# A change to a kernel

A Trainium2 kernel in raw Bass. Each change is traced through the code before it is run; then its result is given, and at the end why.

## The inputs

From the reference program:

~~~python
kernel_name = 'mk_perceiver_d1_seqx_r2_6412f3'
~~~

The reference program's inputs, by name, type and shape:

~~~text
x: float32 [1, 512, 1024]
ctx_512: float32 [1, 8192, 256]
L0_xattn_Wq: float32 [1024, 1024]
L0_xattn_Wkv_expand: float32 [2048, 256]
L0_xattn_Wout: float32 [1024, 1024]
L0_attn_w_gate: float32 [5632, 1024]
L0_attn_norm_gate: float32 [1024]
L0_attn_w_down: float32 [1024, 2816]
L0_attn_norm_down: float32 [2816]
L0_ffn_rms_weight: float32 [1024]
L0_ffn_router_w: float32 [1024, 8]
L0_ffn_w_gate: float32 [8, 1024, 512]
L0_ffn_w_up: float32 [8, 1024, 512]
L0_ffn_w_down: float32 [8, 512, 1024]
L0_ffn_sw_gate: float32 [1024, 512]
L0_ffn_sw_up: float32 [1024, 512]
L0_ffn_sw_down: float32 [512, 1024]
~~~

## The kernel

This version passes the check below. Parts that the changes do not touch are left out, as marked.

~~~python
from contextlib import ExitStack
import concourse.bass as bass
from concourse import mybir
P = 128
TOK, DM, LAT = 512, 1024, 256
NT = TOK // P
KD = DM // P
KL = LAT // P
NH, HD = 16, 64
NPAIR = NH // 2
FB, KB = 2816, 22
GC, GW = 11, 256
NE, FE, KE = 8, 512, 4
# ... lines 14 to 20 stand in the diff
GATHER = (XT_TILES - BLK0) * P
# ... lines 22 to 28 stand in the diff
HBLK = [(3, 0), (2, 512), (0, 896), (1, 1024)]
SOFF = dict(HBLK)
# ... lines 31 to 36 stand in the diff
def program(nc, x, ctxT, wv, wqk, wo, wbit, n_gate, n_down, n_rms, wrt, wmoe, out, rows_dram):
    es = ExitStack()
    with es:
# ... lines 40 to 44 left out
        class Region:
            def __init__(self, at):
                self.at = at
            def __call__(self, name, shape, dt):
# ... lines 49 to 51 left out
                t = nc.alloc_sbuf_tensor_at(name, shape, dt, offset=self.at)
                self.at += (n + 31) // 32 * 32
                assert self.at <= nc.sbuf_usable_end, (name, self.at)
                return t
        keep = Region(base)
# ... lines 57 to 63 stand in the diff
        CST = keep("CST", [P, 4], f32)
        BN = keep("BN", [P, NT, 2, 6], f32)
        MV = keep("MV", [P, NT, 2], f32)
        SM = keep("SM", [P, 128], f32)
        ACCW = keep("ACCW", [P, NABS], f32)
        IOTA8 = keep("IOTA8", [P, 8], f32)
        CNT = keep("CNT", [1, 32], i32)
        SLOT = keep("SLOT", [P, 2, NT], i32)
        RT = keep("RT", [P, 512], f32)
# ... lines 73 to 77 left out
        AMAX = keep("AMAX", [P, GC, NT], f32)
# ... lines 79 to 87 left out
        LG = RT[:, 64:96].rearrange("p (a b) -> p a b", b=8)
        M8 = RT[:, 96:128].rearrange("p (a b) -> p a b", b=8)
        I8F = RT[:, 128:160].rearrange("p (a b) -> p a b", b=8)
        CTF = RT[:, 160:192]
        NEF = RT[:, 192:200]
        AT = RT[:, 200:232].rearrange("p (a b) -> p a b", b=8)
        SLM = RT[:, 232:296].rearrange("p (k t e) -> p k t e", k=2, t=NT)
# ... lines 95 to 98 left out
        XTH = a("XTH", [P, KD, TOK], f32r)
        XTL = a("XTL", [P, KD, TOK], f32r)
        CTH = a("CTH", [P, KL, TOK], f32r)
        CTL = a("CTL", [P, KL, TOK], f32r)
        OTH = a("OTH", [P, KD, TOK], f32r)
        OTL = a("OTL", [P, KD, TOK], f32r)
        WQH = a("WQH", [P, KD + KL, P], f32r)
        WQL = a("WQL", [P, KD + KL, P], f32r)
        QH = a("QH", [P, TOK], f32r)
# ... lines 108 to 115 stand in the diff
        PR = [a(f"PR{h}", [P, STRIP], f32) for h in range(2)]
        RA = [a(f"RA{j}", [P, RAW], f32) for j in range(5)]
        CTX = nc.alloc_sbuf_tensor_at("CTX", [P, KL, TOK], f32, offset=V.manual_sbuf_range[0])
        WVH = nc.alloc_sbuf_tensor_at("WVH", [P, KL, DM], f32r, offset=OTH.manual_sbuf_range[0])
        WVL = nc.alloc_sbuf_tensor_at("WVL", [P, KL, DM], f32r, offset=OTL.manual_sbuf_range[0])
        XN = [nc.alloc_sbuf_tensor_at(f"XN{h}", [P, DM], f32, offset=PR[h].manual_sbuf_range[0]) for h in range(2)]
        w = Region(XTH.manual_sbuf_range[0])
# ... lines 123 to 127 left out
        TD = b("TD", [P, KB, DM], bf16)
        HQ = b("HQ", [P, FB], bf16)
        HQT = [b(f"HQT{s}", [P, KB, P], bf16) for s in range(2)]
        HB = b("HB", [P, NT, FB], f32)
# ... lines 132 to 148 left out
        b.at = max(b.at, c.at)
# ... lines 150 to 165 left out
        BK = [es.enter_context(nc.psum_tensor(f"BK{i}", [P, 1536 if i in (0, 3) else 512], f32))
              for i in (0, 3, 6, 7)]
        STR = BK[0:2]
        bank = [BK[i // 3][:, i % 3 * 512:i % 3 * 512 + 512] if i < 6 else BK[i - 4][:, :] for i in range(8)]
        S = {}
        def s(name):
            if name not in S:
                S[name] = sem(name)
            return S[name]
# ... lines 175 to 181 stand in the diff
                  "rnd", "tern1", "tern", "g_pe", "silu", "h", "hq", "ht_pe", "hqt", "d_pe", "x3",
                  "h3", "h3t_pe", "h3t", "lg_pe", "top", "e1", "pos_pe", "cnt", "slots", "scat", "zero_in", "zero",
                  "dself",
                  "slots_m", "zn", "rows", "y_all", "m_hi", "m_lo", "e_in", "et_pe", "et_hi", "et_lo", "gate_pe", "up_pe", "esilu", "eh", "ht2_pe",
                  "ht_hi", "ht_lo", "y2_pe", "ys_a", "ys_d", "y_st", "fin_in0", "fin_in1", "fin_in2", "fin_in3", "fin", "out"):
            s(n)
        in_a = [sem(f"raw_a{j}") for j in range(5)]
        free_a = [sem(f"free_a{j}") for j in range(5)]
# ... lines 190 to 195 left out
        def three(e, dst, pairs, first, last):
            m, n = None, len(pairs)
            for i, (sh, sl, mh, ml) in enumerate(pairs):
                for j, (st, mv) in enumerate(((sh, mh), (sh, ml), (sl, mh))):
                    m = e.matmul(dst, st, mv, start=first and i == 0 and j == 0, stop=last and i == n - 1 and j == 2)
            return m
        def highs(e, dst, pairs, first=True):
# ... lines 203 to 209 left out
        class Own:
            def __init__(self, e, name):
                self.e, self.sem, self.n = e, s(name), 0
            def __call__(self, ins):
                ins.then_inc(self.sem, 1)
# ... lines 215 to 217 left out
        def col(k):
# ... lines 219 to 232 left out
        def waits(e, *pairs):
            at = [(s(n) if isinstance(n, str) else n, v if isinstance(v, int) else e.snap(v)) for n, v in pairs]
# ... lines 235 to 242 left out
        def layer_norm_stats(e):
            o = own["dve"]
            for t in range(NT):
                if veps[0] == 0:
                    e.wait_ge(s(f"x_in{t}"), 16)
                for h in range(2):
                    ins = e.bn_stats(BN[:, t, h, :], XRES[:, t, h * 512:h * 512 + 512])
# ... lines 250 to 256 left out
            e.scalar_tensor_tensor(out=col(1), in0=MV[:, :, 0:1].rearrange("p a b -> p (a b)"), scalar=-1.0,
                                   in1=col(0), op0=ALU.mult, op1=ALU.mult).then_inc(s("ln"), 1)
        def tile_stats(e, t, eps):
            o = own["dve"]
            for h in range(2):
                ins = e.bn_stats(BN[:, t, h, :], XRES[:, t, h * 512:h * 512 + 512])
# ... lines 263 to 266 left out
            o(e.tensor_scalar(col(2)[:, one], MV[:, t, 1:2], 1e-5, eps, ALU.add, ALU.mult))
            o(e.tensor_tensor(col(2)[:, one], col(2)[:, one], MV[:, t, 1:2], ALU.add))
        @blk.sync
        def _(e):
            e.dma_start(CTX[:, :, :], ctxT).then_inc(s("ctx_in"), 16)
            e.dma_start(RA[0][:, :], wv).then_inc(in_a[0], 16)
            for t in range(NT):
                e.dma_start(XRES[:, t, :], x[t * P:t * P + P, :]).then_inc(s(f"x_in{t}"), 16)
            def qk_load(c):
# ... lines 276 to 300 stand in the diff
            e.dma_start(WR[:, :, :], wrt).then_inc(s("norm_in"), 16)
            def bit_load(j, chunk, waits):
                if waits is not None:
                    e.wait_ge(s("tern"), waits)
                src = wbit[chunk] if isinstance(chunk, int) else \
                    wbit[bass.ds(chunk, 1), :, :].rearrange("a p n -> p (a n)")
                e.dma_start(RB[j][:, :], src).then_inc(in_b[j], 16)
            def down_load(i):
                if not isinstance(i, int) or i:
                    e.wait_ge(s("ternd"), i)
# ... lines 311 to 322 stand in the diff
                    if j % 2:
                        down_load(k * 2 - 1 + j // 2)
            bit_load(0, 20, 17)
            bit_load(1, 21, 18)
            down_load(9)
            down_load(10)
            e.wait_ge(s("h"), 8 + 4 * GC)
            e.dma_start(NR[:, :], n_rms.partition_broadcast(P)).then_inc(s("norm_in"), 16)
            def group_loads(gi, first):
# ... lines 332 to 343 left out
            e.wait_ge(s("rows"), 1)
# ... lines 345 to 348 left out
            def tile(t):
                row, row2 = e.snap((t - NT) * P), e.snap((t - NT + 3) * P)
                waits(e, ("ys_a", t + 1), ("ys_d", t + 1), ("y_st", t * 16 + 16))
                e.dma_start(rows_dram[bass.ds(row, P), :], YS[:, :]).then_inc(s("y_st"), 16)
                e.wait_ge(s("et_pe"), t * 2 + 4)
                e.dma_start(XG[:, :], rows_dram[bass.ds(row2, P), :]).then_inc(s("e_in"), 16)
# ... lines 355 to 366 left out
            e.dma_start(rows_dram[bass.ds(row, P), :], YS[:, :]).then_inc(s("y_st"), 16)
# ... lines 368 to 374 left out
        def _(e):
            for ins in (e.memset(IDF[:, :], 0.0), e.memset(IDB[:, :], 0.0), e.memset(MASK[:, :], 0.0),
                        e.memset(TRI[:, :], 1.0), e.memset(ONEB[:, :], 1.0), e.memset(ONEF[:, :], 1.0),
                        e.memset(CST[:, :], MAGIC),
                        e.iota(I8[:, 0, :], pattern=[[1, 8]], base=0, channel_multiplier=0)):
                ins.then_inc(s("const"), 1)
            e.wait_ge(s("const"), 8)
            for m in (IDF, IDB):
# ... lines 383 to 407 stand in the diff
                e.dma_start(rows_dram[(k - BLK0) * P:(k - BLK0 + 1) * P, :], ZERO[:, :]).then_inc(s("zero"), 16)
            def norm_down(c, t, n):
                e.wait_ge(s("hst"), n + 1)
                at = bass.ds(c * GW, GW)
                e.tensor_tensor(HB[:, t, at], HB[:, t, at], ND[:, at], ALU.mult).then_inc(s("hnd"), 1)
# ... lines 413 to 426 left out
            e.sem_inc(s("rows"), 1)
# ... lines 428 to 434 left out
        def _(e):
            own["dve"] = o = Own(e, "dself")
            e.sem_inc(s("ot_lo"), 1)
# ... lines 438 to 442 left out
            e.tensor_tensor(WVL[:, :, :], r3(RA[0][:, :], 2), WVH[:, :, :].bitcast(f32), ALU.subtract)\
                .then_inc(free_a[0], 1)
            layer_norm_stats(e)
            for t in range(NT):
                e.wait_ge(s("v_pe"), 2 * t + 2)
                e.tensor_copy(V[:, t, 512:1024], bank[VB[(2 * t + 1) % 4]]).then_inc(s("v_ev1"), 1)
            for n in range(2 * NT):
                t, q = divmod(n, 2)
                e.wait_ge(s("xt_hi"), n + 1)
                e.tensor_tensor(XTL[:, 4 * q:4 * q + 4, t * P:t * P + P], r3(bank[2 + n % 4], 4),
                                XTH[:, 4 * q:4 * q + 4, t * P:t * P + P].bitcast(f32), ALU.subtract)\
                    .then_inc(s("xt_lo"), 1)
            def absum(j, column, n):
# ... lines 456 to 513 stand in the diff
            for t in range(NT):
                e.wait_ge(s("y_tile"), t + 1)
                for q in range(2):
                    v = XRES[:, t, q * 512:q * 512 + 512]
                    ins = e.tensor_tensor(v, bank[2 * t + q], v, ALU.add)
                ins.then_inc(s("x2"), 1)
                e.wait_ge(s("x2"), t + 1)
                tile_stats(e, t, 1e-8)
                o(e.scalar_tensor_tensor(out=Z[:, t, :], in0=XRES[:, t, :], scalar=col(1)[:, t:t + 1], in1=NG[:, :],
# ... lines 523 to 537 left out
            e.tensor_scalar(col(9), col(7), MC[:, 0:1], 1.0 / 127.0, ALU.mult, ALU.mult).then_inc(s("z"), 1)
# ... lines 539 to 551 left out
            def down_own(i, n):
                at = TD[:, bass.ds(2 * i, 2), :].rearrange("p a b -> p (a b)")
                e.wait_ge(s("raw_d"), i * 16 + 16)
                e.tensor_scalar(at.bitcast(i16), RD[:, :], SW[:, 1:2], None, ALU.mult).then_inc(s("rnd_o"), 1)
                e.wait_ge(s("rnd_o"), n + 1)
                e.tensor_scalar(at, at.bitcast(i16), 1.0, -1.0, ALU.min, ALU.max).then_inc(s("ternd"), 1)
            def down_clamp(i, n):
                at = TD[:, bass.ds(2 * i, 2), :].rearrange("p a b -> p (a b)")
                e.wait_ge(s("rnd_d"), n + 1)
                e.tensor_scalar(at, RD16, 1.0, -1.0, ALU.min, ALU.max).then_inc(s("ternd"), 1)
            def hidden_block(c, t, n, bank_):
                at = bass.ds(c * GW, GW)
# ... lines 564 to 602 left out
            def last_groups(t):
                for i in range(2):
                    hidden_block(9 + i, t, 36 + 2 * t + i, bank[4 * (1 - i) + t])
                    if i:
                        e.wait_ge(s("hnd"), 36 + 2 * t + 2)
                        for k in (9, 10):
                            ins = e.tensor_reduce(AMAX[:, k, t:t + 1], HB[:, t, k * GW:k * GW + GW], AX.X, ALU.max,
                                                  apply_absolute_value=True)
                        ins.then_inc(s("hmx"), 1)
            def hidden_scale(t0):
# ... lines 613 to 615 left out
                for t in range(t0, t0 + 2):
                    e.bn_aggr(MVH[:, t, :], BH[:, t, :, :].rearrange("p a b -> p (a b)"))
                    ins = e.tensor_reduce(col(11)[:, t:t + 1], AMAX[:, :, t:t + 1].rearrange("p a b -> p (a b)"), AX.X,
# ... lines 619 to 641 left out
            def second_residual(t):
                for q in range(2):
                    v = XRES[:, t, q * 512:q * 512 + 512]
                    e.wait_ge(s("d_pe"), 2 * t + q + 1)
                    ins = e.scalar_tensor_tensor(out=v, in0=bank[2 * (t % 2) + q], scalar=col(8)[:, t:t + 1], in1=v,
                                                 op0=ALU.mult, op1=ALU.add)
                ins.then_inc(s("x3"), 1)
# ... lines 649 to 655 left out
            def rows_lo(t):
                for q in range(2):
                    e.wait_ge(s("et_hi"), t * 2 + q + 1)
                    e.tensor_tensor(ETL[:, 4 * q:4 * q + 4, :], r3(bank[4 + q], 4),
                                    ETH[:, 4 * q:4 * q + 4, :].bitcast(f32), ALU.subtract).then_inc(s("et_lo"), 1)
# ... lines 661 to 669 left out
            def shared_result(t):
                e.wait_ge(s("y2_pe"), t + 2)
                for q in range(2):
                    v = XRES[:, t, q * 512:q * 512 + 512]
                    ins = e.tensor_tensor(v, bank[2 + q], v, ALU.add)
                ins.then_inc(s("ys_d"), 1)
# ... lines 676 to 722 left out
            for t in range(NT):
                ins = e.max(M8[:, t, :], LG[:, t, :])
            o(ins)
            for t in range(NT):
                ins = e.max_index(I8[:, t, :], M8[:, t, :], LG[:, t, :])
            o(ins)
            o(e.tensor_copy(I8F[:, :, :], I8[:, :, :]))
            e.tensor_tensor(E1[:, :, :], M8[:, :, 1:2], M8[:, :, 0:1], ALU.subtract).then_inc(s("top"), 1)
            for k in range(2):
                for t in range(NT):
                    ins = e.tensor_scalar(M0B[:, k, t, :], IOTA8[:, :], I8F[:, t, k:k + 1], None, ALU.is_equal)
# ... lines 734 to 752 left out
            for t in range(NT):
                ins = e.scalar_tensor_tensor(out=AT[:, t, :], in0=CTF[:, 11:19], scalar=float(P),
                                             in1=bank[7][:, 64 + 8 * t:72 + 8 * t], op0=ALU.mult, op1=ALU.add)
            o(ins)
            for k in range(2):
                ins = e.tensor_tensor(SLM[:, k, :, :], AT[:, :, :], M0B[:, k, :, :], ALU.mult)
# ... lines 759 to 801 left out
        def _(e):
# ... lines 803 to 806 left out
            e.activation(CTH[:, :, :], CTX[:, :, :], ACT.Copy).then_inc(s("ct_hi"), 1)
            e.wait_ge(in_a[0], 16)
            e.activation(WVH[:, :, :], r3(RA[0][:, :], 2), ACT.Copy).then_inc(s("wv_hi"), 1)
            def v_left(t):
                e.wait_ge(s("v_pe"), 2 * t + 1)
                e.activation(V[:, t, 0:512], bank[VB[2 * t % 4]], ACT.Copy).then_inc(s("v_ev0"), 1)
            def xt_evac(t):
                for q in range(2):
                    n = 2 * t + q
# ... lines 816 to 824 stand in the diff
            e.wait_ge(s("ln"), 1)
            normed(XN[0][:, :], 0, "xn")
            v_left(1)
            normed(XN[1][:, :], 1, "xn")
            v_left(2)
            v_left(3)
# ... lines 831 to 894 stand in the diff
            def rounded(j, use):
                e.wait_ge(in_b[j], use * 16)
                e.activation(RB16[j], RB[j][:, :], ACT.Copy, scale=SW[:, 0:1]).then_inc(s("rnd"), 1)
            def rounded_down(i):
                e.wait_ge(s("raw_d"), i * 16 + 16)
                e.activation(RD16, RD[:, :], ACT.Copy, scale=SW[:, 1:2]).then_inc(s("rnd_d"), 1)
# ... lines 901 to 911 left out
            def gate_block(n, t, bank_):
                waits(e, ("g_pe", n + 2), ("h", n + 5))
                e.activation(SG[:, t, :], bank_[:, 0:GW], ACT.Silu, scale=col(9)[:, t:t + 1]).then_inc(s("silu"), 1)
# ... lines 915 to 941 left out
            def hidden_t(t):
                for q, (k0, k1) in enumerate(HGRP):
                    e.wait_ge(s("ht_pe"), 3 * t + q + 1)
                    e.activation(HQT[t % 2][:, k0:k1, :], r3(bank[4 + q].bitcast(bf16)[:, 0:P * (k1 - k0)], k1 - k0),
                                 ACT.Copy).then_inc(s("hqt"), 1)
# ... lines 947 to 954 left out
            def router_rows(t):
                root(e, col(2)[:, t:t + 1], col(3)[:, t:t + 1])
                e.wait_ge(s("ln"), t + 2)
                e.activation(H3[:, t, :], H3[:, t, :], ACT.Copy, scale=col(5)[:, t:t + 1]).then_inc(s("h3"), 1)
# ... lines 959 to 965 left out
            for t in range(NT):
# ... lines 967 to 971 left out
                e.activation(H3T[:, 0:4, :], r3(bank[HB3[t % 2][0]], 4), ACT.Copy).then_inc(s("h3t"), 1)
            def rows_hi(t):
                for q in range(2):
                    e.wait_ge(s("et_pe"), t * 2 + q + 1)
                    e.activation(ETH[:, 4 * q:4 * q + 4, :], r3(bank[4 + q], 4), ACT.Copy).then_inc(s("et_hi"), 1)
# ... lines 977 to 979 left out
            def result(t):
                waits(e, ("y2_pe", t + 1), ("y_st", t * 16 + 16))
                e.activation(YS[:, 0:512], bank[2], ACT.Copy).then_inc(s("ys_a"), 1)
            def hidden(t):
# ... lines 984 to 986 left out
                e.activation(HTH[:, :, :], r3(bank[6], 4), ACT.Copy).then_inc(s("ht_hi"), 1)
# ... lines 988 to 1011 left out
        def _(e):
            e.sem_inc(s("g_pe"), 1)
            e.wait_ge(s("ct_lo"), 1)
            e.wait_ge(free_a[0], 1)
            for n in range(2 * NT):
                t, q = divmod(n, 2)
                if n >= 4:
                    e.wait_ge(s(f"v_ev{n % 2}"), (n - 4) // 2 + 1)
# ... lines 1020 to 1026 stand in the diff
                    n = 2 * t + q
                    if n >= 4:
                        e.wait_ge(s("xt_lo"), n - 3)
                    for k in range(4):
                        m = e.transpose(bank[2 + n % 4][:, k * P:k * P + P],
                                        XN[t % 2][:, (4 * q + k) * P:(4 * q + k + 1) * P], IDF[:, :])
                    m.then_inc(s("xt_pe"), 1)
# ... lines 1034 to 1098 stand in the diff
                                [(OTH[:, k, t * P:t * P + P], OTL[:, k, t * P:t * P + P],
                                  WOH[m % 2][:, k % 2, cs], WOL[m % 2][:, k % 2, cs]) for k in (2 * m, 2 * m + 1)],
                                m == 0, m == 3)
                if m == 3:
                    ins.then_inc(s("y_tile"), 1)
                elif m < 2 and t == NT - 1:
                    ins.then_inc(s("y_pe"), 1)
# ... lines 1106 to 1199 left out
            def tile(t, gi, rows=None):
# ... lines 1201 to 1218 left out
                def at(k, q):
# ... lines 1220 to 1242 left out
def kernel(**inputs):
# ... lines 1244 to 1254 left out
    wq_c = chunks(g["L0_xattn_Wq"].T, P).reshape(NPAIR, P, KD * P)
    wk_c = chunks(wkv[:DM].T, P).reshape(NPAIR, P, KL * P)
# ... lines 1257 to 1259 left out
    down_c = g["L0_attn_w_down"].T.reshape(GC, 2, P, DM).transpose(0, 2, 1, 3).reshape(GC, P, RAW)
    def expert(wgate, wup, wdown):
        def rows(a, k):
            return a.reshape(k, P, -1).transpose(1, 0, 2).reshape(1, P, 2 * RAW)
        return [halves(rows(wgate, KD)), halves(rows(wup, KD)), halves(rows(wdown, KE))]
    moe = expert(g["L0_ffn_sw_gate"], g["L0_ffn_sw_up"], g["L0_ffn_sw_down"])
    for k in range(NE):
        moe += expert(g["L0_ffn_w_gate"][k], g["L0_ffn_w_up"][k], g["L0_ffn_w_down"][k])
    arrays = {
# ... lines 1269 to 1275 stand in the diff
        "wrt": g["L0_ffn_router_w"].reshape(KD, P, NE).transpose(1, 0, 2),
        "wmoe": np.concatenate(moe, axis=0),
    }
    arrays = {k: np.ascontiguousarray(v) for k, v in arrays.items()}
# ... lines 1280 to 1282 left out
    out = nc.dram_tensor("out", (TOK, DM), f32, kind="ExternalOutput").ap()
    rows = nc.dram_tensor("rows", (DRAM_TILES * P, DM), f32, kind="Internal").ap()
# ... lines 1285 to 1287 left out
~~~

## The check

Each version is built for the chip and then run in the instruction-level simulator with its race detector on. The run must end, and the outputs must be finite and agree with the reference within bounds. A version can fail by a data race, a semaphore race, a deadlock, NaN or inf, wrong values, a read of memory that it has not written, or a refusal by the build. The simulator fills memory that was never written with NaN and refuses most reads of bytes that still belong to an earlier tile.

## Change 1, to the kernel above

~~~diff
--- before.py
+++ after.py
@@ -14,7 +14,7 @@
 NGRP = NE + 1
 RAW = 2048
 NABS = 2 * GC + GC
-ABSP = 4
+NPRE = 8
 MAXT = NT + (2 * TOK // P + NE - 1)
 XT_TILES = MAXT + 2
 BLK0 = NT - 1
@@ -22,7 +22,9 @@
 DRAM_TILES = MAXT + NT + 2
 HB3 = ((0, 1), (5, 6))
 VB = (6, 7, 0, 1)
-WO_SLOTS = (0, 2, 3, 4)
+WO_SLOTS = (3, 4, 0, 2)
+WO_IN = (3, 3, 10, 10)
+WQA = 6
 HGRP = ((0, 8), (8, 16), (16, 22))
 MAGIC = 12582912.0
 RSQRT0 = 1597463007
@@ -31,6 +33,7 @@
 TBLK = [(0, 0), (1, 512), (3, 896), (2, 1024)]
 TOFF = dict(TBLK)
 STRIP = 1280
+MBLK = ((384, 128, True), (768, 256, True), (1152, 128, True))
 f32, f32r, bf16 = mybir.dt.float32, mybir.dt.float32r, mybir.dt.bfloat16
 i16, i32, u32 = mybir.dt.int16, mybir.dt.int32, mybir.dt.uint32
 ALU, ACT, AX = mybir.AluOpType, mybir.ActivationFunctionType, mybir.AxisListType
@@ -57,7 +60,7 @@
         XRES = keep("XRES", [P, NT, DM], f32)
         IDF = keep("IDF", [P, P], f32)
         IDB = keep("IDB", [P, P], bf16)
-        MASK = keep("MASK", [P, P], bf16)
+        MASK = keep("MASK", [P, 2 * P], bf16)
         TRI = keep("TRI", [P, P], bf16)
         ONEB = keep("ONEB", [P, P], bf16)
         ONEF = keep("ONEF", [P, P], f32)
@@ -108,8 +111,8 @@
         QL = a("QL", [P, TOK], f32r)
         KH = a("KH", [P, TOK], f32r)
         KLo = a("KLo", [P, TOK], f32r)
-        VH = a("VH", [P, NT, P], f32r)
-        VL = a("VL", [P, NT, P], f32r)
+        VH = a("VH", [P, NT, 3, HD], f32r)
+        VL = a("VL", [P, NT, 3, HD], f32r)
         PTH = [a(f"PTH{h}", [P, STRIP], f32r) for h in range(2)]
         PTL = [a(f"PTL{h}", [P, STRIP], f32r) for h in range(2)]
         V = a("V", [P, NT, DM], f32)
@@ -175,7 +178,7 @@
         for n in ("const", "bn", "mv", "v_eps", "sqrt", "newton", "ln",
                   "x_in0", "x_in1", "x_in2", "x_in3", "ctx_in", "norm_in",
                   "xn", "xt_pe", "xt_hi", "xt_lo", "ct_hi", "ct_lo", "wv_hi", "wv_lo", "v_pe", "v_ev0", "v_ev1",
-                  "wq_hi", "wq_lo", "q_pe", "k_pe", "q_hi", "q_lo", "k_hi", "k_lo", "vp_hi", "vp_lo", "s_pe",
+                  "wq_hi", "wq_a", "q_pe", "k_pe", "q_hi", "q_lo", "k_hi", "k_lo", "vp_hi", "vp_lo", "s_pe",
                   "nmax", "exp", "rsum", "pn", "t_pe", "pt_hi", "pt_lo", "av_pe", "ot_hi", "ot_lo", "bank67",
                   "absa", "absd", "raw_d", "rnd_d", "rnd_o", "ternd", "hst", "hmx", "wo_hi", "wo_lo", "y_pe", "x2",
                   "y_tile", "hnd", "zrnd", "wsum", "wsum_pe", "wscale", "z_sq", "z", "zq", "zt_pe", "xq",
@@ -276,25 +279,40 @@
                 e.wait_ge(free_a[0], c + 1)
                 src = wqk[c] if isinstance(c, int) else wqk[bass.ds(c, 1), :, :].rearrange("a p n -> p (a n)")
                 e.dma_start(RA[0][:, 0:STRIP], src).then_inc(in_a[0], 16)
-            def sum_loads(c, first):
-                for j in range(1, 5):
-                    if not first:
-                        e.wait_ge(free_a[j], c)
-                    e.dma_start(RA[j][:, :], wbit[bass.ds(c * ABSP + j - 1, 1), :, :]
-                                .rearrange("a p n -> p (a n)")).then_inc(in_a[j], 16)
+            def sum_load(j, chunk, uses):
+                if uses is not None:
+                    e.wait_ge(free_a[j], uses)
+                src = wbit[chunk] if isinstance(chunk, int) else \
+                    wbit[bass.ds(chunk, 1), :, :].rearrange("a p n -> p (a n)")
+                e.dma_start(RA[j][:, :], src).then_inc(in_a[j], 16)
+            def wo_load(m):
+                e.dma_start(RA[WO_SLOTS[m]][:, :], wo[m]).then_inc(in_a[WO_SLOTS[m]], 16)
             qk_load(0)
-            sum_loads(0, True)
+            for n in range(4):
+                sum_load(1 + n, n, None)
             qk_load(1)
+            for n in range(4):
+                sum_load(1 + n, 4 + n, 1)
+            for m in range(2):
+                e.wait_ge(free_a[WO_SLOTS[m]], 2)
+                wo_load(m)
             with e.Fori(1, NPAIR - 1) as c:
                 qk_load(c + 1)
-                sum_loads(c, False)
-            sum_loads(NPAIR - 1, False)
-            for m, j in enumerate(WO_SLOTS):
-                e.wait_ge(free_a[j], NPAIR + 1 if j == 0 else NPAIR)
-                e.dma_start(RA[j][:, :], wo[m]).then_inc(in_a[j], 16)
-            e.wait_ge(free_a[1], NPAIR)
-            e.dma_start(RA[1][:, :], wbit[NABS - 1]).then_inc(in_a[1], 16)
-            e.wait_ge(s("ot_lo"), 2 * NPAIR + 1)
+                for j in (1, 2):
+                    sum_load(j, c * 2 + NPRE - 3 + j, c + 1)
+            for j in (1, 2):
+                sum_load(j, 2 * (NPAIR - 1) + NPRE - 3 + j, NPAIR)
+            e.wait_ge(free_a[0], NPAIR + 1)
+            wo_load(2)
+            e.wait_ge(free_a[2], NPAIR + 1)
+            wo_load(3)
+            e.wait_ge(s("wo_lo"), 1)
+            for i in range(6):
+                sum_load((1, 3)[i % 2], 22 + 2 * i, (NPAIR + 1 + i // 2, 2 + i // 2)[i % 2])
+                if i < 5:
+                    e.wait_ge(s("wo_lo"), 2)
+                    sum_load(4, 23 + 2 * i, 2 + i)
+            e.wait_ge(s("ot_lo"), NPAIR + 1)
             e.wait_ge(s("wo_lo"), 1)
             e.dma_start(NG[:, :], n_gate.partition_broadcast(P)).then_inc(s("norm_in"), 16)
             e.dma_start(ND[:, :], n_down.partition_broadcast(P)).then_inc(s("norm_in"), 16)
@@ -311,12 +329,15 @@
                 src = wbit[2 * GC + i] if isinstance(i, int) else \
                     wbit[bass.ds(i + 2 * GC, 1), :, :].rearrange("a p n -> p (a n)")
                 e.dma_start(RD[:, :], src).then_inc(s("raw_d"), 16)
-            e.wait_ge(free_a[1], NPAIR + 1)
-            for j in range(4):
-                e.wait_ge(s("wo_lo"), min(j + 2, 4))
-                bit_load(j, j, None)
-                if j == 1:
-                    down_load(0)
+            e.wait_ge(s("wo_lo"), 4)
+            e.wait_ge(free_a[1], NPAIR + 4)
+            bit_load(0, 0, None)
+            e.wait_ge(free_a[3], 5)
+            bit_load(1, 1, None)
+            down_load(0)
+            e.wait_ge(free_a[4], 7)
+            bit_load(2, 2, None)
+            bit_load(3, 3, None)
             with e.Fori(1, 5) as k:
                 for j in range(4):
                     bit_load(j, k * 4 + j, k * 4 + j - 3)
@@ -383,25 +404,29 @@
                 e.affine_select(out=m[:, :], in_=m[:, :], compare_op=ALU.not_equal, fill=1.0, base=0,
                                 pattern=[[-1, P]], channel_multiplier=1).then_inc(s("const"), 1)
             e.affine_select(out=MASK[:, :], in_=MASK[:, :], compare_op=ALU.is_ge, fill=-1e30, base=0,
-                            pattern=[[-1, P]], channel_multiplier=1).then_inc(s("const"), 1)
+                            pattern=[[0, 2], [-1, P]], channel_multiplier=1).then_inc(s("const"), 1)
             e.affine_select(out=TRI[:, :], in_=TRI[:, :], compare_op=ALU.is_gt, fill=0.0, base=0,
                             pattern=[[1, P]], channel_multiplier=-1).then_inc(s("const"), 1)
             e.tensor_copy(IOTA8[:, :], I8[:, 0, :]).then_inc(s("const"), 1)
+            for T in (VH, VL):
+                e.memset(T[:, :, 1, :].bitcast(f32), 0.0).then_inc(s("const"), 1)
             def w_lo(c):
-                e.wait_ge(s("wq_hi"), c + 1)
-                e.tensor_tensor(WQL[:, :, :].rearrange("p a b -> p (a b)"), RA[0][:, 0:STRIP],
-                                WQH[:, :, :].rearrange("p a b -> p (a b)").bitcast(f32), ALU.subtract)\
-                    .then_inc(free_a[0], 1)
+                for q, at in enumerate((slice(0, WQA * P), slice(WQA * P, STRIP))):
+                    e.wait_ge(s("wq_hi"), c * 2 + q + 1)
+                    e.tensor_tensor(WQL[:, :, :].rearrange("p a b -> p (a b)")[:, at], RA[0][:, at],
+                                    WQH[:, :, :].rearrange("p a b -> p (a b)")[:, at].bitcast(f32), ALU.subtract)\
+                        .then_inc((s("wq_a"), free_a[0])[q], 1)
             def v_lo(c):
                 e.wait_ge(s("vp_hi"), c + 1)
-                e.tensor_tensor(VL[:, :, :], V[:, :, bass.ds(c * P, P)], VH[:, :, :].bitcast(f32), ALU.subtract)\
+                e.tensor_tensor(VL[:, :, 0:3:2, :], V[:, :, bass.ds(c * P, P)].rearrange("p t (a b) -> p t a b", a=2),
+                                VH[:, :, 0:3:2, :].bitcast(f32), ALU.subtract)\
                     .then_inc(s("vp_lo"), 1)
             w_lo(0)
             with e.Fori(1, NPAIR) as c:
                 w_lo(c)
                 v_lo(c - 1)
             v_lo(NPAIR - 1)
-            e.wait_ge(s("ot_lo"), 2 * NPAIR + 1)
+            e.wait_ge(s("ot_lo"), NPAIR + 1)
             e.memset(ZERO[:, :], 0.0).then_inc(s("zero_in"), 1)
             e.wait_ge(s("zero_in"), 1)
             for k in range(NT, XT_TILES):
@@ -456,58 +481,77 @@
                 e.wait_ge(in_a[j], n)
                 e.tensor_reduce(ACCW[:, column], RA[j][:, :], AX.X, ALU.add, apply_absolute_value=True)\
                     .then_inc(free_a[j], 1)
-            def close_pair(c):
-                for h in range(2):
-                    e.wait_ge(s("pt_hi"), 2 * c - 1 + h)
-                    e.tensor_tensor(PTL[h][:, :], STR[h][:, 0:STRIP], PTH[h][:, :].bitcast(f32), ALU.subtract)\
-                        .then_inc(s("pt_lo"), 1)
-                for h in range(2):
-                    rows = slice(HD * h, HD * h + HD)
-                    e.wait_ge(s("ot_hi"), 2 * c - 1 + h)
-                    e.tensor_tensor(OTL[rows, bass.ds(c - 1, 1), :].rearrange("p a n -> p (a n)"),
-                                    bank[6 + h][rows, :],
-                                    OTH[rows, bass.ds(c - 1, 1), :].rearrange("p a n -> p (a n)").bitcast(f32),
-                                    ALU.subtract).then_inc(s("ot_lo"), 1)
-            def pair(c, first):
+            def k_split(c):
+                e.wait_ge(s("k_hi"), c + 1)
+                e.tensor_tensor(KLo[:, :], bank[7], KH[:, :].bitcast(f32), ALU.subtract).then_inc(s("k_lo"), 1)
+            def q_split(c):
                 e.wait_ge(s("q_hi"), c + 1)
                 e.scalar_tensor_tensor(out=QL[:, :], in0=bank[6], scalar=HD ** -0.5, in1=QH[:, :].bitcast(f32),
                                        op0=ALU.mult, op1=ALU.subtract).then_inc(s("q_lo"), 1)
-                e.wait_ge(s("k_hi"), c + 1)
-                e.tensor_tensor(KLo[:, :], bank[7], KH[:, :].bitcast(f32), ALU.subtract).then_inc(s("k_lo"), 1)
-                if not first:
-                    close_pair(c)
+            def row_maxima(c):
                 for h in range(2):
-                    e.wait_ge(s("s_pe"), 2 * c + h + 1)
-                    for i, off in HBLK:
+                    for n, (i, off) in enumerate(HBLK):
+                        if h == 0 and n != 2:
+                            e.wait_ge(s("s_pe"), c * 3 + (1, 2, 0, 3)[n])
                         ins = e.tensor_reduce(NM[:, h, i:i + 1], STR[h][:, off:off + P * (i + 1)], AX.X, ALU.max,
                                               negate=True)
-                    ins.then_inc(s("nmax"), 1)
-                absum(2, bass.ds(c * ABSP + 1, 1), c * 16 + 16)
+                        if n != 1:
+                            ins.then_inc(s("nmax"), 1)
+            def normalise(c):
                 for h in range(2):
-                    e.wait_ge(s("exp"), 2 * c + h + 1)
+                    e.wait_ge(s("exp"), c * 2 + h + 1)
                     e.reciprocal(RSI[:, h, :], RS[:, h, :]).then_inc(s("rsum"), 1)
-                    e.wait_ge(s("rsum"), 2 * c + h + 1)
+                    e.wait_ge(s("rsum"), c * 2 + h + 1)
                     for i, off in HBLK:
                         v = PR[h][:, off:off + P * (i + 1)]
                         ins = e.tensor_scalar(v, v, RSI[:, h, i:i + 1], None, ALU.mult)
                     ins.then_inc(s("pn"), 1)
-                absum(4, bass.ds(c * ABSP + 3, 1), c * 16 + 16)
-            pair(0, True)
+            def probs_lo(c):
+                for h in range(2):
+                    e.wait_ge(s("pt_hi"), c * 2 + h + 1)
+                    e.tensor_tensor(PTL[h][:, :], STR[h][:, 0:STRIP], PTH[h][:, :].bitcast(f32), ALU.subtract)\
+                        .then_inc(s("pt_lo"), 1)
+            def out_lo(c):
+                at = bass.ds(c, 1)
+                e.wait_ge(s("ot_hi"), c + 1)
+                e.tensor_tensor(OTL[:, at, :].rearrange("p a n -> p (a n)"), bank[7],
+                                OTH[:, at, :].rearrange("p a n -> p (a n)").bitcast(f32), ALU.subtract)\
+                    .then_inc(s("ot_lo"), 1)
+            absum(2, slice(1, 2), 16)
+            absum(4, slice(3, 4), 16)
+            k_split(0)
+            absum(2, slice(5, 6), 32)
+            q_split(0)
+            absum(4, slice(7, 8), 32)
             with e.Fori(1, NPAIR) as c:
-                pair(c, False)
+                row_maxima(c - 1)
+                normalise(c - 1)
+                k_split(c)
+                probs_lo(c - 1)
+                q_split(c)
+                absum(2, bass.ds(c * 2 + NPRE - 1, 1), c * 16 + 32)
+                out_lo(c - 1)
+            row_maxima(NPAIR - 1)
+            normalise(NPAIR - 1)
             def wo_lo(m):
                 j = WO_SLOTS[m]
                 e.wait_ge(s("wo_hi"), m + 1)
                 e.tensor_tensor(WOL[m % 2][:, :, :], r3(RA[j][:, :], 2), WOH[m % 2][:, :, :].bitcast(f32),
                                 ALU.subtract).then_inc(s("wo_lo"), 1)
             wo_lo(0)
-            close_pair(NPAIR)
-            for m in range(1, 4):
-                wo_lo(m)
-            for j in (2, 4):
-                e.wait_ge(free_a[j], NPAIR)
-            e.wait_ge(free_a[1], NPAIR + 1)
-            e.wait_ge(free_a[3], NPAIR)
+            probs_lo(NPAIR - 1)
+            wo_lo(1)
+            out_lo(NPAIR - 1)
+            for i in range(2):
+                absum(4, slice(23 + 2 * i, 24 + 2 * i), 16 * (4 + i))
+            wo_lo(2)
+            absum(4, slice(27, 28), 16 * 6)
+            wo_lo(3)
+            for i in range(3, 5):
+                absum(4, slice(23 + 2 * i, 24 + 2 * i), 16 * (4 + i))
+            e.wait_ge(free_a[1], NPAIR + 4)
+            e.wait_ge(free_a[3], 5)
+            e.wait_ge(free_a[4], 7)
             e.tensor_reduce(WS[:, 0:1], ACCW[:, 0:2 * GC], AX.X, ALU.add)
             e.tensor_reduce(WS[:, 1:2], ACCW[:, 2 * GC:NABS], AX.X, ALU.add).then_inc(s("wsum"), 1)
             e.wait_ge(s("norm_in"), 48)
@@ -816,9 +860,10 @@
                     e.wait_ge(s("xt_pe"), n + 1)
                     e.activation(XTH[:, 4 * q:4 * q + 4, t * P:t * P + P], r3(bank[2 + n % 4], 4), ACT.Copy)\
                         .then_inc(s("xt_hi"), 1)
-            def w_hi(c):
+            def w_hi(c, q):
+                at = slice(0, WQA * P) if q == 0 else slice(WQA * P, STRIP)
                 e.wait_ge(in_a[0], c * 16 + 32)
-                e.activation(WQH[:, :, :].rearrange("p a b -> p (a b)"), RA[0][:, 0:STRIP], ACT.Copy)\
+                e.activation(WQH[:, :, :].rearrange("p a b -> p (a b)")[:, at], RA[0][:, at], ACT.Copy)\
                     .then_inc(s("wq_hi"), 1)
             v_left(0)
             root(e, col(2), col(3))
@@ -831,64 +876,79 @@
             for t in range(NT):
                 xt_evac(t)
                 if t == 0:
-                    w_hi(0)
+                    w_hi(0, 0)
+                    w_hi(0, 1)
                 if t + 2 < NT:
                     e.wait_ge(s("xt_pe"), 2 * (t + 1))
                     normed(XN[t % 2][:, :], t + 2, "xn")
             def absum(j, column, n):
                 e.wait_ge(in_a[j], n)
                 e.activation(RA[j][:, :], RA[j][:, :], ACT.Abs, accum_out=ACCW[:, column]).then_inc(free_a[j], 1)
-            def close_probs(c):
-                for h in range(2):
-                    e.wait_ge(s("t_pe"), 2 * c - 1 + h)
-                    e.activation(PTH[h][:, :], STR[h][:, 0:STRIP], ACT.Copy).then_inc(s("pt_hi"), 1)
-            def close_out(c):
-                for h in range(2):
-                    rows = slice(HD * h, HD * h + HD)
-                    e.wait_ge(s("av_pe"), 2 * c - 1 + h)
-                    e.activation(OTH[rows, bass.ds(c - 1, 1), :].rearrange("p a n -> p (a n)"), bank[6 + h][rows, :],
-                                 ACT.Copy).then_inc(s("ot_hi"), 1)
-            def pair(c, first, last):
+            def k_split(c, more):
+                e.wait_ge(s("k_pe"), c + 1)
+                e.activation(KH[:, :], bank[7], ACT.Copy).then_inc(s("k_hi"), 1)
+                if more:
+                    w_hi(c + 1, 0)
+            def q_split(c, more):
                 e.wait_ge(s("q_pe"), c + 1)
                 e.activation(QH[:, :], bank[6], ACT.Copy, scale=HD ** -0.5).then_inc(s("q_hi"), 1)
-                e.wait_ge(s("k_pe"), c + 1)
-                e.activation(KH[:, :], bank[7], ACT.Copy).then_inc(s("k_hi"), 1)
-                if not first:
-                    close_probs(c)
-                if not last:
-                    w_hi(c + 1)
-                if not first:
-                    close_out(c)
-                else:
-                    e.wait_ge(s("v_ev1"), NT)
-                    e.wait_ge(s("v_ev0"), NT)
-                e.activation(VH[:, :, :], V[:, :, bass.ds(c * P, P)], ACT.Copy).then_inc(s("vp_hi"), 1)
+                if more:
+                    w_hi(c + 1, 1)
+            def values_hi(c):
+                e.activation(VH[:, :, 0:3:2, :], V[:, :, bass.ds(c * P, P)].rearrange("p t (a b) -> p t a b", a=2),
+                             ACT.Copy).then_inc(s("vp_hi"), 1)
+            def exponentials(c):
                 for h in range(2):
-                    e.wait_ge(s("nmax"), 2 * c + h + 1)
-                    for i, off in HBLK:
+                    for n, (i, off) in enumerate(HBLK):
+                        if n != 2:
+                            e.wait_ge(s("nmax"), c * 6 + 3 * h + (1, 2, 0, 3)[n])
                         ins = e.activation(PR[h][:, off:off + P * (i + 1)], STR[h][:, off:off + P * (i + 1)],
                                            ACT.Exp, bias=NM[:, h, i:i + 1], accum_out=RS[:, h, i:i + 1])
                     ins.then_inc(s("exp"), 1)
-                absum(1, bass.ds(c * ABSP, 1), c * 16 + 16)
-                absum(3, bass.ds(c * ABSP + 2, 1), c * 16 + 16)
-            pair(0, True, False)
+            def probs_hi(c):
+                for h in range(2):
+                    e.wait_ge(s("t_pe"), c * 2 + h + 1)
+                    e.activation(PTH[h][:, :], STR[h][:, 0:STRIP], ACT.Copy).then_inc(s("pt_hi"), 1)
+            def out_hi(c):
+                e.wait_ge(s("av_pe"), c + 1)
+                e.activation(OTH[:, bass.ds(c, 1), :].rearrange("p a n -> p (a n)"), bank[7], ACT.Copy)\
+                    .then_inc(s("ot_hi"), 1)
+            absum(1, slice(0, 1), 16)
+            absum(3, slice(2, 3), 16)
+            k_split(0, True)
+            absum(1, slice(4, 5), 32)
+            q_split(0, True)
+            e.wait_ge(s("v_ev1"), NT)
+            e.wait_ge(s("v_ev0"), NT)
+            values_hi(0)
+            absum(3, slice(6, 7), 32)
+            def pair(c, more):
+                exponentials(c - 1)
+                k_split(c, more)
+                probs_hi(c - 1)
+                q_split(c, more)
+                absum(1, bass.ds(c * 2 + NPRE - 2, 1), c * 16 + 32)
+                out_hi(c - 1)
+                values_hi(c)
             with e.Fori(1, NPAIR - 1) as c:
-                pair(c, False, False)
-            pair(NPAIR - 1, False, True)
+                pair(c, True)
+            pair(NPAIR - 1, False)
+            exponentials(NPAIR - 1)
             def wo_hi(m):
                 j = WO_SLOTS[m]
-                e.wait_ge(in_a[j], 16 * (NPAIR + 2 if j == 0 else NPAIR + 1))
+                e.wait_ge(in_a[j], 16 * WO_IN[m])
                 if m >= 2:
                     e.wait_ge(s("y_pe"), m - 1)
                 e.activation(WOH[m % 2][:, :, :], r3(RA[j][:, :], 2), ACT.Copy).then_inc(s("wo_hi"), 1)
-            e.wait_ge(s("k_pe"), NPAIR)
+            e.wait_ge(s("q_pe"), NPAIR)
             wo_hi(0)
-            close_probs(NPAIR)
+            probs_hi(NPAIR - 1)
             wo_hi(1)
-            close_out(NPAIR)
-            wo_hi(2)
-            wo_hi(3)
-            absum(1, slice(NABS - 1, NABS), NPAIR * 16 + 16)
+            out_hi(NPAIR - 1)
+            for i in range(6):
+                if i in (2, 4):
+                    wo_hi(1 + i // 2)
+                absum((1, 3)[i % 2], slice(22 + 2 * i, 23 + 2 * i), 16 * ((NPAIR + 2, 4)[i % 2] + i // 2))
             def squares(T, J, t, acc, count):
                 e.activation(J, T, ACT.Square, accum_out=acc).then_inc(s(count), 1)
             root(e, col(2), col(3))
@@ -1020,7 +1080,7 @@
                 three(e, bank[VB[n % 4]], [(CTH[:, k, t * P:t * P + P], CTL[:, k, t * P:t * P + P],
                                             WVH[:, k, q * 512:q * 512 + 512], WVL[:, k, q * 512:q * 512 + 512])
                                            for k in range(KL)], True, True).then_inc(s("v_pe"), 1)
-            e.wait_ge(s("const"), 13)
+            e.wait_ge(s("const"), 15)
             for t in range(NT):
                 e.wait_ge(s("xn"), t + 1)
                 for q in range(2):
@@ -1034,65 +1094,75 @@
             e.wait_ge(s("v_ev0"), NT)
             e.wait_ge(s("v_ev1"), NT)
             e.wait_ge(s("xt_lo"), 2 * NT)
-            def project(c, first):
+            def part(ks, hi, lo, at):
+                return [(WQH[:, at + k, :], WQL[:, at + k, :], hi[:, k, :], lo[:, k, :]) for k in ks]
+            def project_first(c):
+                e.wait_ge(s("wq_a"), c + 1)
+                three(e, bank[6], part(range(4), XTH, XTL, 0), True, False)
+                e.wait_ge(s("ot_lo"), c if not isinstance(c, int) or c else 1)
+                three(e, bank[7], part(range(KL), CTH, CTL, 4), True, True).then_inc(s("k_pe"), 1)
+            def project_rest(c):
                 e.wait_ge(free_a[0], c + 2)
-                if not first:
-                    e.wait_ge(s("ot_lo"), 2 * c - 1)
-                three(e, bank[6], [(WQH[:, k, :], WQL[:, k, :], XTH[:, k, :], XTL[:, k, :]) for k in range(KD)],
-                      True, True).then_inc(s("q_pe"), 1)
-                three(e, bank[7], [(WQH[:, KD + k, :], WQL[:, KD + k, :], CTH[:, k, :], CTL[:, k, :])
-                                   for k in range(KL)], True, True).then_inc(s("k_pe"), 1)
+                three(e, bank[6], part(range(4, KD), XTH, XTL, KL), False, True).then_inc(s("q_pe"), 1)
             def scores(c):
+                for h in range(2):
+                    for col, n, first in MBLK:
+                        e.matmul(STR[h][:, col:col + n], IDB[:, :], MASK[:, 0:n], start=first, stop=False,
+                                 skip_group_check=True)
                 e.wait_ge(s("q_lo"), c + 1)
                 e.wait_ge(s("k_lo"), c + 1)
+                for i, off in HBLK:
+                    w = P * (i + 1)
+                    q = slice(i * P, i * P + P)
+                    for j, (a, b) in enumerate(((QH, KH), (QH, KLo), (QL, KH))):
+                        for h in range(2):
+                            rows = slice(HD * h, HD * h + HD)
+                            m = e.matmul(STR[h][:, off:off + w], a[rows, q], b[rows, 0:w], start=False, stop=j == 2,
+                                         skip_group_check=True)
+                    if i != 2:
+                        m.then_inc(s("s_pe"), 1)
+            def transposes(c):
                 for h in range(2):
-                    rows = slice(HD * h, HD * h + HD)
-                    for i, off in HBLK:
-                        w = P * (i + 1)
-                        q = slice(i * P, i * P + P)
-                        three(e, STR[h][:, off:off + w], [(QH[rows, q], QL[rows, q], KH[rows, 0:w], KLo[rows, 0:w])],
-                              True, False)
-                        m = e.matmul(STR[h][:, off + i * P:off + w], IDB[:, :], MASK[:, :], start=False, stop=True)
-                    m.then_inc(s("s_pe"), 1)
-            def attend(c, wait_banks):
-                for h in range(2):
-                    e.wait_ge(s("pn"), 2 * c - 1 + h)
+                    e.wait_ge(s("pn"), c * 2 + h + 1)
                     for i, off in HBLK:
                         for j in range(i + 1):
                             at = TOFF[j] + (i - j) * P
                             m = e.transpose(STR[h][:, at:at + P], PR[h][:, off + j * P:off + j * P + P], IDF[:, :])
                     m.then_inc(s("t_pe"), 1)
-                if wait_banks:
-                    e.wait_ge(s("q_lo"), c + 1)
-                    e.wait_ge(s("k_lo"), c + 1)
-                e.wait_ge(s("vp_lo"), c)
-                def part(h, V1, P1, first, last):
+            def attend(c, more):
+                if more:
+                    e.wait_ge(s("k_lo"), c + 2)
+                e.wait_ge(s("vp_lo"), c + 1)
+                e.wait_ge(s("pt_hi"), c * 2 + 2)
+                for n, (V1, P1) in enumerate(((VH, PTH), (VL, PTH), (VH, PTL))):
+                    if n == 2:
+                        e.wait_ge(s("pt_lo"), c * 2 + 2)
                     for j in range(NT):
                         off, w = TOFF[j], TOK - j * P
-                        m = e.matmul(bank[6 + h][:, j * P:TOK], V1[:, j, :], P1[h][:, off:off + w],
-                                     start=first and j == 0, stop=last and j == NT - 1)
-                    return m
-                for h in range(2):
-                    e.wait_ge(s("pt_hi"), 2 * c - 1 + h)
-                    part(h, VH, PTH, True, False)
-                    part(h, VL, PTH, False, False)
-                for h in range(2):
-                    e.wait_ge(s("pt_lo"), 2 * c - 1 + h)
-                    part(h, VH, PTL, False, True).then_inc(s("av_pe"), 1)
-            project(0, True)
+                        for h in range(2):
+                            m = e.matmul(bank[7][:, j * P:TOK],
+                                         V1[:, j, h:h + 2, :].rearrange("p a b -> p (a b)"), P1[h][:, off:off + w],
+                                         start=n + j + h == 0, stop=n == 2 and j == NT - 1 and h == 1,
+                                         skip_group_check=True)
+                m.then_inc(s("av_pe"), 1)
+            project_first(0)
+            project_rest(0)
             scores(0)
             with e.Fori(1, NPAIR) as c:
-                project(c, False)
-                attend(c, True)
+                project_first(c)
+                transposes(c - 1)
+                project_rest(c)
+                attend(c - 1, True)
                 scores(c)
-            attend(NPAIR, False)
+            transposes(NPAIR - 1)
+            attend(NPAIR - 1, False)
             steps = [(m, t) for m in range(2) for t in range(NT)] + \
                 [(2, 0), (2, 1), (3, 0), (2, 2), (3, 1), (2, 3), (3, 2), (3, 3)]
             for m, t in steps:
                 if t == 0:
                     e.wait_ge(s("wo_lo"), m + 1)
                 if m == 0 and t == NT - 1:
-                    e.wait_ge(s("ot_lo"), 2 * NPAIR + 1)
+                    e.wait_ge(s("ot_lo"), NPAIR + 1)
                 for q in range(2):
                     cs = slice(q * 512, q * 512 + 512)
                     ins = three(e, bank[2 * t + q],
@@ -1269,7 +1339,7 @@
         "x": g["x"][0],
         "ctxT": g["ctx_512"][0, :TOK].T.reshape(KL, P, TOK).transpose(1, 0, 2),
         "wv": wkv[DM:].T.reshape(KL, P, DM).transpose(1, 0, 2).reshape(P, RAW),
-        "wqk": np.concatenate([wq_c, wk_c], axis=2),
+        "wqk": np.concatenate([wq_c[:, :, :4 * P], wk_c, wq_c[:, :, 4 * P:]], axis=2),
         "wo": g["L0_xattn_Wout"].T.reshape(4, 2, P, DM).transpose(0, 2, 1, 3).reshape(4, P, RAW),
         "wbit": np.concatenate([gate_c, down_c], axis=0),
         "n_gate": g["L0_attn_norm_gate"], "n_down": g["L0_attn_norm_down"], "n_rms": g["L0_ffn_rms_weight"],
~~~

### Trace

1. Diff in order.
   - Constants: `NPRE = 8`, `WO_SLOTS = (3, 4, 0, 2)`, `WO_IN`, `WQA`, `MBLK`.
   - SBUF: `MASK` becomes 2P wide; `VH`/`VL` become `[P, NT, 3, HD]`.
   - Semaphores: `wq_lo` becomes `wq_a`.
   - Sync: new `sum_load`/`wo_load` schedule on RA0..RA4; new waits before `bit_load`.
   - Pool: wider mask, two zero memsets, `w_lo` in two parts, strided `v_lo`.
   - Vector and Scalar: pair split into pieces; new `nmax`, `s_pe`, `ot_hi`, `ot_lo` counts; absums moved.
   - PE: q projection in two parts on bank 6, masks first, both heads' output in bank 7, `const` 15.
   - Host: `wqk` order.

2. Weight order. The host gives q chunks 0-3, k chunks 0-1, q chunks 4-7. `part(range(KL), CTH, CTL, 4)` reads slots 4,5. `part(range(4, KD), ..., KL)` reads slots 6..9. The first part is 6*128 = 768 columns, slots 0..5, so it holds all that `project_first` reads. These indices match.

3. Weight overwrite. `w_hi(c + 1, 0)` follows `k_pe >= c+1`, whose matmul is the last of `project_first(c)`. TensorE matmuls complete in program order, so slots 0..5 are free. `w_hi(c + 1, 1)` follows `q_pe >= c+1`. Pool waits `wq_hi >= 2c+1`, then `2c+2`; PE waits `wq_a >= c+1` and `free_a[0] >= c+2` (wv gives 1, `w_lo(c)` makes c+2). Closed.

4. Does bank 6 survive its open group? `project_first` starts with start=True, k goes to bank 7, transposes go to banks 0-5, then `project_rest` uses start=False. The Trainium skill's PSUM page has first_mm clear bits only in the bank it writes, so nothing clears bank 6.

5. Masks. Blocks: i=3 at 0..511, i=2 at 512..895, i=0 at 896..1023, i=1 at 1024..1279. Diagonals start at 384, 768, 896, 1152. `MBLK` covers 384+128, 768+256, 1152+128, one start per bank 0,1,2 of each STR. The later start=False scores overwrite clear columns and add onto masked ones. `pattern=[[0, 2], [-1, P]]` makes two equal causal halves, and the memset covers the widened tile. Values are correct.

6. Are the STR banks free at the masks? For c=0, PE waited for `v_ev0`, `v_ev1` at NT and `xt_lo` at 2*NT. Later, `attend(c-1)` waits `pt_hi` and `pt_lo` at 2c, covering both readers. Heads alternate between row groups but write different banks (STR[0] and STR[1]), which avoids the row-tile collision.

7. Maxima counts. `s_pe` rises at blocks 3, 0, 1: three per pair. Vector waits 3c+1, 3c+2, 3c+3, so bank 1 is read only after both its blocks; each increment sits on head 1, after head 0. `nmax` rises after entries 0, 2, 3, three per head. Scalar waits 6c+3h+1, +2, +3, so it enters bank 1 only after Vector left it. For c=7, h=1 the last wait is 42+3+3 = 48 = 8*6.

8. Bank 7. For k of pair c, the last use is `out_lo(c-2)`, which gives ot_lo = 1+(c-1) = c, exactly the wait; c=0 waits 1 and gets it from the `sem_inc`. `attend(c-1)` waits `k_lo >= c+1`, after both k splits. Final ot_lo is 9 = `NPAIR + 1`, matching Sync, Pool and PE.

9. Combined output. h=0 takes slots 0,1 = [V0, 0]; h=1 takes 1,2 = [0, V1]. The product puts head 0 on rows 0-63 and head 1 on 64-127 and adds zero elsewhere. The first matmul starts at j=0, 512 columns wide, so every later write accumulates. Are the zeros written before use? Both memsets raise `const`: 8+2+1+1+1+2 = 15, and PE waits 15. Operand `VH[:, :, 0:3:2, :]` has three free dimensions, inside the 4-D tensor layout. The memset writes an f32 view of an f32r tile; the skill does not say whether a builder check concerns that.

10. Reuse of split buffers. `values_hi(c)` follows `out_hi(c-1)`, which waited `av_pe >= c`; PE's `vp_lo` wait there also closes Pool's read. PTH is rewritten after that same wait, PTL after `out_lo(c-1)`. QH and KH are rewritten after q_pe/k_pe of c, both after `scores(c-1)`. NM is rewritten after the `exp` waits. PR is rewritten after `t_pe`.

11. Deadlock in trip c=1? PE: k, `transposes(0)` (needs pn), rest (needs `w_lo(1)`), attend (needs k_lo 2, vp_lo 1, pt_lo 2), scores. Vector: maxima, normalise, k, probs, q, absum, out. Scalar: exp, k with `w_hi(2,0)`, probs, q, absum, out, values. `w_hi(2,0)` needs `qk_load(2)`, which waits free_a[0] = 3 from `w_lo(1)`, fed by Scalar's prologue. Pool's `w_lo(2)` waits wq_hi 6, but `v_lo(0)` stands before it. `out_lo` needs av_pe, whose pt_lo is earlier on Vector. No cycle. For c=7, more=False leaves wq_hi at 16, and Pool's last wait is 16.

12. Sum slots. Chunks 0..7 are prologue, 2c+6 and 2c+7 give 8..21, the tail gives 22..32: 33 = NABS. RA1: 2+7 = 9 absums, then waits 9, 10, 11, loads reach 160, 176, 192, final free 12. RA3: two sums, wo at 48, then 64, 80, 96, final free 5. RA4: wo at 48, then 64..128, free 7. RA0: wv + 8 + wo = 10. RA2: 9 + wo = 10, after free 9. All match `WO_IN` and the absum waits.

13. Tail cycle? Sync's chunk 29 waits free_a[4] >= 5, after `wo_lo(2)`, fed by Scalar's `wo_hi(2)` at i=2, which needs y_pe 1. PE gives that after ot_lo 9, already issued by `out_lo(7)`. Chunk 31 waits free 6, after `wo_lo(3)`, fed at i=4; chunk 30 is loaded before it. It progresses. `wo_hi(0)` now waits `q_pe`, the last reader of XTH/XTL. The final WS reads wait on RA1, RA3, RA4; RA2's absums are older on Vector's own queue than RA4's last absum, so the wait on RA4 covers them.

14. Later buffers. `bit_load` 0 follows wo_lo 4 and RA1's last absum, 1 and RD follow RA3, 2 and 3 follow RA4. The RB, RD, NG and ZERO offsets are left out, so their overlaps cannot be checked. `VH`/`VL` grow 1024 bytes each and `MASK` 256. Printed keep buffers add to 22048 bytes (21.5 KiB), the working set to 186368; 208416 against 212992 leaves 4576 for hidden buffers and base. The total cannot be formed fully.

15. Weighing: every printed count and bank handover closes. The riskiest new access is the shared bank 7, closed by the `ot_lo` wait in `project_first` and `k_lo >= c + 2` in `attend`. Residual risks are space and a build check on the f32-view memset. The forecast is a pass.

Verdict before the run: it passes the check (chance of passing: 83 in 100).

### Result

The version passed the check. It also gave the right result on a Trainium2 chip.

## Why change 1 passed

A near version was refused by the build:

~~~text
AssertionError: memset: ap has dtype dt.float32r, which MEMSET cannot write (the compiler back end fails NEFF generation with NCC_IXCG864, an ISA check); memset a float32 bitcast of the access pattern instead, ap.bitcast(dt.float32), which fills it with the constant's float32 bits (a float32r matmul truncates the low 12 mantissa bits of whatever the tile holds)
  line 1355, in kernel: program(nc, *args, out, rows)
  line 395, in program: @blk.gpsimd
  line 412, in _: e.memset(T[:, :, 1, :], 0.0).then_inc(s("const"), 1)
~~~

From that version to this one:

~~~diff
--- before.py
+++ after.py
@@ -410,5 +410,5 @@
             e.tensor_copy(IOTA8[:, :], I8[:, 0, :]).then_inc(s("const"), 1)
             for T in (VH, VL):
-                e.memset(T[:, :, 1, :], 0.0).then_inc(s("const"), 1)
+                e.memset(T[:, :, 1, :].bitcast(f32), 0.0).then_inc(s("const"), 1)
             def w_lo(c):
                 for q, at in enumerate((slice(0, WQA * P), slice(WQA * P, STRIP))):
@@ -1081,5 +1081,5 @@
                                             WVH[:, k, q * 512:q * 512 + 512], WVL[:, k, q * 512:q * 512 + 512])
                                            for k in range(KL)], True, True).then_inc(s("v_pe"), 1)
-            e.wait_ge(s("const"), 13)
+            e.wait_ge(s("const"), 15)
             for t in range(NT):
                 e.wait_ge(s("xn"), t + 1)
~~~

The likeliest break is the shared output bank. `attend` multiplies three 64-wide slots of `VH` and `VL`: head 0 takes slots 0 and 1, head 1 takes slots 1 and 2. Both heads accumulate into `bank[7]`, so slot 1 must hold zeros.

`e.memset(T[:, :, 1, :].bitcast(f32), 0.0)` writes those zeros. The near version lacked `.bitcast(f32)`, and its message gives the rule: MEMSET cannot write `dt.float32r`, so a float32 bitcast must be filled instead. The build stopped there.

The near version also had `e.wait_ge(s("const"), 13)`. Now 8 + 2 + 3 + 2 increments make 15, and PE waits for 15 after the V projection, so its transposes and attention start with both zero fills complete. The refusal came first, so the effect of waiting for 13 is not run.

By the code, bank 7 is handed over safely. The key product of pair c waits for `ot_lo` at c, which `out_lo(c-2)` supplies. `attend(c - 1, True)` waits for `k_lo` at c+1. The last `attend` has no such wait, and its `pt_lo` wait comes only before its third product, after bank 7 is already being written. The `pn` wait at 16 in `transposes(NPAIR - 1)` guards it: that count needs `normalise(NPAIR - 1)`, which stands after `out_lo(6)` on Vector.

The PSUM page's rule that `first_mm` clears its bank's bits on the quadrants the matmul writes, here all four, lets a single start serve both heads.

The trace in hindsight. The forecast was right. Steps 8 and 9 decided it: the bank 7 handovers, and the zero slots with their count of 15. Step 9 left open whether a builder check concerns the f32-view memset. The near message settles that: the bare float32r form is refused and the bitcast form is the one it asks for. Step 8 did not treat the last `attend`, which has no `k_lo` wait; `pn` at 16, awaited in the transposes before it, orders it after `out_lo(6)`. Step 14 rested partly on left-out lines. Its printed sums recount to 22048 and 186368 bytes, leaving 4576, and the successful build settles the space doubt. The chip run gave the right result too.

To carry over. When zero padding is added to a float32r matmul operand, check that the memset writes a float32 bitcast and that the consumer's waits cover every new fill. When two heads then share one PSUM bank, check each handover of that bank, including the last pair outside the loop.
